# A change to a kernel

A Trainium2 kernel in raw Bass. Each change is traced through the code before it is run; then its result is given, and at the end why.

## The inputs

The reference program's inputs, by name, type and shape:

~~~text
x: float32 [16, 128, 256]
ctx_2048: float32 [16, 128, 256]
mask_BxSx4224_bf0: bool [16, 128, 528]
L0_xattn_wq: float32 [256, 256]
L0_xattn_wk: float32 [256, 256]
L0_xattn_wv: float32 [256, 256]
L0_xattn_wo: float32 [256, 256]
L0_ffn_wa: float32 [256, 16]
L0_ffn_rg: float32 [16, 256, 128]
L0_ffn_rgb: float32 [16, 128]
L0_ffn_rw1: float32 [16, 256, 128]
L0_ffn_rb1: float32 [16, 128]
L0_ffn_rw2: float32 [16, 128, 256]
L0_ffn_rb2: float32 [16, 256]
L0_ffn_sg: float32 [2, 256, 128]
L0_ffn_sgb: float32 [2, 128]
L0_ffn_sw1: float32 [2, 256, 128]
L0_ffn_sb1: float32 [2, 128]
L0_ffn_sw2: float32 [2, 128, 256]
L0_ffn_sb2: float32 [2, 256]
L1_xattn_Wq: float32 [128, 128]
L1_xattn_bq: float32 [128]
L1_xattn_Wk: float32 [32, 128]
L1_xattn_bk: float32 [32]
L1_xattn_Wv: float32 [32, 128]
L1_xattn_bv: float32 [32]
L1_xattn_Wo: float32 [128, 128]
L1_xattn_bo: float32 [128]
L1_ffn_W_up: float32 [1024, 256]
L1_ffn_W_gate: float32 [1024, 256]
L1_ffn_W_down: float32 [256, 1024]
~~~

## The kernel

This version passes the check below. Parts that the changes do not touch are left out, as marked.

~~~python
from contextlib import ExitStack
import numpy as np
import concourse.bass as bass
from concourse import mybir
ALU = mybir.AluOpType
ACT = mybir.ActivationFunctionType
AX = mybir.AxisListType
F32 = mybir.dt.float32
BF16 = mybir.dt.bfloat16
F16 = mybir.dt.float16
U32 = mybir.dt.uint32
I32 = mybir.dt.int32
P = 128
B = 16
D = 256
DB = D // P
GB = 4
NG = B // GB
TOK = GB * P
E = 16
ES = 18
F = 128
DE = 1024
EB = DE // P
H = 16
KV = 4
HD = P // H
T = D
TERMS = 3
ROWS = 48
X_SCALE = 1024.0
SPLIT_TOP = 8192.0
TINY = 1e-12
LN_EPS = 1e-5
QUANT_EPS = 1e-8
THIRDS = 3
ET = ES // THIRDS
CHUNKS = 3 * THIRDS
EW = 6 * D
BLOCKS = 2 * B + E
# ... lines 41 to 47 stand in the diff
LATE = SHARED_FIRST + PAIRS
AHEAD = 2
STARTS = 2 * NG + 3
OWNERS = STARTS + 7
TAILS = OWNERS + 4
QUARTERS = 4
LOADS = [u for u in UNITS if u[0] == "routed" or u[2] == 0]
XT_SLOTS = 6
WS_SLOTS = 4
YO_SLOTS = 3
def load_of(i):
    kind, n, _ = UNITS[i]
    return LOADS.index((kind, n, 0))
LAST_USER = {load_of(i): i for i in range(len(UNITS))}
def rows_in(l):
    return sum((16 if LOADS[k][0] == "shared" else 32) for k in range(l % XT_SLOTS, l + 1, XT_SLOTS))
def stage_of(what, i):
    if i >= LATE:
        return what + "5"
    return "downr" if what == "down" and UNITS[i][0] == "routed" else what
PAIRS_C = GB // 2
SPG = PAIRS_C * KV
DVE_SPLITS = (0, 1, 3)
STEPS = NG * SPG
def pauses(s):
    g, o = divmod(s, SPG)
    return o == SPG - 1 and 1 <= g <= NG - 2 or o == 0 and 2 <= g <= NG - 1
def scores():
    at, t = [], 0
    for s in range(STEPS + 2):
        room = 0 if pauses(s) else STEPS if s > STEPS else min(2, max(0, s - 2 - t))
        at.append(list(range(t, min(t + room, STEPS))))
        t += len(at[-1])
    return at
def front():
    p = [("rows0", 0), ("xt", 0), ("q", 0), ("rows0", 1), ("mags", 0), ("k", 0), ("mags", 1), ("mags", 2), ("s", 0), ("mags", 3)]
    mags = {(0, "v"): (4,), (0, "pt"): (5, 6), (0, "q"): (7, 8)}
    high = {(0, "kv1"): (0,), (1, "pt"): (1,), (1, "k"): (2,), (1, "kv1"): (3,), (2, "pt"): (4,), (2, "k"): (5,), (3, "pt"): (6,),
            (3, "route"): (7,)}
    sent = {(2, "pt"): (0,), (2, "k"): (1, 2), (2, "kv1"): (3,), (3, "pt"): (4,), (3, "at"): (5,), (3, "gates"): (6,),
            (3, "split_keys"): (7,)}
    for g in range(NG):
        later = [("xt", g + 1)] if g + 1 < NG else []
        later += [("v", g), ("pt", g)]
        later += [("q", g + 1)] if g + 1 < NG else []
        later += [("xt2", g - 1)] if g else []
        later += [("at", g)]
        later += [("k", g + 1)] if g + 1 < NG else []
        later += [("scales",)] if g == 0 else []
        later += [("route", g - 1), ("gates", g - 1)] if g else []
        later += [("o", g)]
        later += [("rows0", g + 2)] if g + 2 < NG else []
        later += [("s", g + 1)] if g + 1 < NG else []
        ranked = [("rank", g - 1)] if g else []
        if g + 1 < NG:
            later += [("rows1", g), ("kv1", g), ("split_keys", g)] + ranked
        else:
            later += [("kv1", g)] + ranked + [("ahead", n) for n in range(AHEAD)] + [("rows1", g), ("split_keys", g)]
        later += [("spot", g - 1)] if g else []
        for piece in later:
            p += [piece] + [("mags", n) for n in mags.get((g, piece[0]), ())] + [("high", n) for n in high.get((g, piece[0]), ())]
# ... lines 109 to 124 stand in the diff
    for i in range(len(UNITS)):
        p += [("down", i)]
        if i + 2 < len(UNITS):
            p += [("hidden", i + 2)]
        p += [("evict", i)]
# ... lines 130 to 136 stand in the diff
    side = [[], [], [], []]
    if g == 0 and o in (2, 3):
        for k in range(2):
            side[2 + k] += [("quant", 2, 2 * (o - 2) + k)]
    if g + 1 < NG:
        t = GB * (g + 1)
        if o == 1:
            for n in range(GB):
                side[n] += [("combine", t + n)]
            side[2] += [("rows2", t // 2)]
        if o == 2:
            side[0] += [("rows2", t // 2 + 1)]
        if o == 3:
            side[0] += [("keys", g + 1)]
            side[1] += [("q1", t)]
            side[2] += [("q1r", t)]
            side[3] += [("q1", t + 1)]
        if o == 4:
            side[0] += [("q1r", t + 1)]
            side[1] += [("q1", t + 2)]
            side[2] += [("q1r", t + 2)]
            side[3] += [("q1", t + 3)]
        if o == 5:
            side[0] += [("q1r", t + 3)]
            side[3] += [("gather", 2 * g + 4), ("gather", 2 * g + 5)] if g + 2 < NG else []
    if g:
        n = 2 * (g - 1)
        if o == 0:
            side[3] += [("inv", n)]
        if o == 1:
            side[3] += [("nd", n)]
        if o == 2 and g < NG:
            side[1] += [("o1", n)]
            side[2] += [("o1s", n)]
        if o == 4:
            side[1] += [("inv", n + 1)]
        if o == 5:
            side[1] += [("nd", n + 1)]
        if o == 6:
            side[1] += [("o1", n + 1)]
            side[2] += [("o1s", n + 1)]
            side[3] += [("rows4", g - 1)]
    if pauses(s):
        if o:
            e = EB * (g - 1)
            side[0] += [("xt4", g - 1)]
            side[1] += [("ffn", e)]
            side[2] += [("ffn", e + 1), ("prod", e), ("ffn", e + 2)]
            side[3] += [("prod", e + 1), ("ffn", e + 3), ("prod", e + 2)]
        else:
            e = EB * (g - 2)
            side[0] += [("ffn", e + 4), ("prod", e + 3), ("ffn", e + 5)]
            side[1] += [("prod", e + 4), ("ffn", e + 6), ("prod", e + 5)]
            side[2] += [("ffn", e + 7), ("prod", e + 6), ("prod", e + 7)]
            side[3] += [("down4", 2 * g - 4), ("down4", 2 * g - 3), ("down4s", g - 2)]
    return side
def attention():
    p, flushed, last = [], set(), -1
    for s, steps in enumerate(scores()):
        going, side = s < STEPS, around(s)
        tiles = [(t, k) for t in steps for k in range(4)]
        each = len(tiles) // 4
        for n in range(4):
            if n == 1 and s % 2 == 0 and 0 < s <= STEPS:
                p += [("mt", s // 2 - 1)]
            if going:
                p += [("max", KV * s + n)]
            for t, k in tiles[each * n:each * n + each]:
                behind = t > 0 and t - 1 not in flushed
                if behind and k % 2 == 0:
                    p += [("pv", 2 * (t - 1) + k // 2)]
                p += [("st", 4 * t + k)]
                if behind and k == 2:
                    p += [("take", t - 1)]
                last = t
            if pauses(s) and n < 2 and last not in flushed:
                p += [("pv", 2 * last + n)]
                if n:
                    p += [("take", last)]
                    flushed.add(last)
# ... lines 217 to 233 left out
def tiles_of(piece):
# ... lines 235 to 241 left out
    if what in ("route", "rank", "turned", "total"):
# ... lines 243 to 245 left out
    if what == "blocks":
# ... lines 247 to 249 left out
    if what == "ahead" or what == "hidden" and n >= AHEAD:
        parts = 2 if UNITS[n][0] == "routed" else 1
        return [(stage_of(m, n), n, "st" if n >= LATE else "main", 1, parts) for m in ("gate", "up")]
    if what == "down":
        return [(stage_of("down", n), n, "st" if n >= LATE else "main", 1, 1)]
    if what == "ct":
        return [("ct", n, "main", 1, 1)]
    if what == "tails":
        return [("tails5", n, "st", 1, 2)]
    if what == "wsum":
        return [("wsum5", n, "st", 1, 1)]
    if what == "q1":
        return [("q1", n, "max", 1, 2)]
# ... lines 263 to 279 left out
class Ring:
    def __init__(self):
        self.bank, self.full, self.empty, self.parts, self.after, self.counter = {}, {}, {}, {}, {}, {}
        owner, at, filled, emptied = {}, dict.fromkeys(RINGS, 0), {}, {}
        for piece in PIECES:
            for stage, n, ring, size, parts in tiles_of(piece):
# ... lines 286 to 289 left out
                filled[counter] = filled.get(counter, 0) + 1
                emptied[stage] = emptied.get(stage, 0) + parts
# ... lines 292 to 310 left out
def build(nc, a):
    with ExitStack() as ctx:
# ... lines 313 to 324 left out
        raw = part(wqkvo, 0, 2048)
# ... lines 326 to 345 left out
        wsum, wscale, half, ffn_c = sb("wsum", [P, 3, 2]), sb("wscale", [P, 3]), sb("half", [P, 3, 2]), sb("ffn_c", [P, 4])
        stats = [sb(f"stats{n}", [P, B, 6]) for n in range(2)]
        mv = [sb(f"mv{n}", [P, B, 2]) for n in range(2)]
        var = [sb(f"var{n}", [P, B]) for n in range(2)]
        rstd = [sb(f"rstd{n}", [P, B]) for n in range(2)]
        nmax, rsum, rinv = sb("nmax", [P, B]), sb("rsum", [P, B]), sb("rinv", [P, B])
# ... lines 352 to 355 left out
        topw = sb("topw", [P, B, 2])
        hot = sb("hot", [P, B, 2, E])
        comb = sb("comb", [P, B, ES])
        cnt, cnt_sum = sb("cnt", [P, B, E], BF16), sb("cnt_sum", [P, E])
        cum = sb("cum", [P, NG + 1, E], BF16)
        places = sb("places", [P, B, E])
        spotf, spot = sb("spotf", [P, 2 * GB]), sb("spot", [P, 2 * B], U32)
        moved = sb("moved", [P, E])
        posf, pos = sb("posf", [P, 2 * B]), sb("pos", [P, 2 * B], U32)
        need, blocks_of, blocks_row = sb("need", [E, E]), sb("blocks_of", [E, 1]), sb("blocks_row", [E, E])
        total = sb("total", [E, 1])
# ... lines 367 to 371 left out
        Vs = sb("Vs", [P, B * 2 * KV * (HD + 1) + 32 - HD - 1])
# ... lines 373 to 375 left out
        acc = sb("acc", [P, B, D])
        xrow = sb("xrow", [P, 4096])
        rows = part(xrow, 0, 4096, F16).rearrange("p (b k) -> p b k", b=B)
# ... lines 379 to 397 left out
        XT = [part(RS, 512 * k, 512, F16).rearrange("p (c n) -> p c n", c=4) for k in range(XT_SLOTS)]
# ... lines 399 to 403 left out
        ranks_by_choice = part(RS, 7168, 512).rearrange("p (n e) -> p n e", n=2 * B)
        late_places = part(RS, 7680, 256).rearrange("p (b e) -> p b e", b=B)
# ... lines 406 to 425 left out
        xd = nc.dram_tensor("rows_scratch", [B * P, 2 * D], F16, kind="Internal").ap()
# ... lines 427 to 429 left out
        qd = nc.dram_tensor("q_scratch", [B, TERMS, P, T], BF16, kind="Internal").ap()
        ud = nc.dram_tensor("inv_scratch", [B // 2, KV, KV, 2, T], F32, kind="Internal").ap()
# ... lines 432 to 448 left out
        xt_in = sems("xt_in", XT_SLOTS)
# ... lines 450 to 492 left out
        def _(sp):
# ... lines 494 to 504 left out
                experts = slice(third * ET, (third + 1) * ET)
                w = a[("wg", "wu", "w2")[m]][experts]
                if m == 2:
                    sp.dma_start(W_raw[:, experts, m, :], w.rearrange("e f d -> f e d")).then_inc(w_chunk[c], 16)
                else:
                    for d in range(DB):
                        sp.dma_start(W_raw[:, experts, m, d * F:(d + 1) * F],
                                     w[:, d * P:(d + 1) * P, :].rearrange("e p f -> p e f")).then_inc(w_chunk[c], 16)
            load_x(0)
            for dst, src in ((wq0, "wq0"), (wk0, "wk0")):
                sp.dma_start(dst, a[src].rearrange("(b p) e -> p b e", p=P)).then_inc(w_attn0, 16)
            load_ctxT(0)
            load_x(1)
            for dst, src in ((wv0, "wv0"), (wo0, "wo0")):
                sp.dma_start(dst, a[src].rearrange("(b p) e -> p b e", p=P)).then_inc(w_attn0v, 16)
            load_ctx(0)
            sp.dma_start(gb[:], a["gb"]).then_inc(w_small, 16)
            sp.dma_start(ub[:], a["ub"]).then_inc(w_small, 16)
            load_chunk(6)
            load_ctxT(1)
            for dst, src in ((wk1, "wk1"), (wk1r, "wk1r"), (wv1, "wv1"), (bk1, "bk1"), (rope, "rope")):
                sp.dma_start(dst[:], a[src]).then_inc(w_small, 16)
            sp.dma_start(bv1[:], a["bv1"].broadcast_to([P, KV * HD])).then_inc(w_small, 16)
            load_chunk(7)
            load_ctx(1)
            load_x(2)
            load_chunk(8)
            load_x(3)
            sp.dma_start(wa[:], a["wa"].rearrange("(b p) e -> p b e", p=P)).then_inc(w_small, 16)
            sp.dma_start(b2[:], a["b2"]).then_inc(w_small, 16)
            sp.dma_start(iota_e[:], a["iota"].broadcast_to([P, E])).then_inc(w_small, 16)
            for c in range(3):
                load_chunk(c)
            from_rows = {}
            def load_rows(l):
                kind, n, _ = LOADS[l]
                slot = l % XT_SLOTS
                if l >= XT_SLOTS:
                    last = LAST_USER[l - XT_SLOTS]
                    sp.wait_ge(*full(stage_of("up", last), last))
                if kind == "shared":
                    sp.wait_ge(xd_stored[n // 2], 16)
                    sp.dma_start_transpose(XT[slot], xd[2 * P * n:2 * P * (n + 1), :]).then_inc(xt_in[slot], 16)
                    return
                if n == 0:
                    sp.wait_ge(xs_zeroed, 16)
                    sp.wait_ge(scattered, 16 * 2 * B)
                    sp.wait_ge(*empty("blocks", 0, 2))
                if n % 2 == 0:
                    _, from_rows[n] = nc.values_load_multi_w_load_instructions(
                        from_of[0:1, 2 * n:2 * n + 4], engines=[mybir.EngineType.SP], min_val=0, max_val=E * REGION - P,
                        skip_runtime_bounds_check_because="a block ends in its expert's region and begins there or in the zeros ahead of it; it is 0 where no expert holds it")
                for b in range(2):
                    first = from_rows[n - n % 2][2 * (n % 2) + b]
                    sp.dma_start_transpose(XT[slot][:, :, b * P:(b + 1) * P], xs[bass.ds(first, P), :]).then_inc(xt_in[slot], 16)
            def first_routed_rows():
                for l in range(SHARED_FIRST // 2, SHARED_FIRST // 2 + XT_SLOTS):
                    load_rows(l)
            def load_raw(n):
                if n:
                    sp.wait_ge(tern_done, QUARTERS * n)
                else:
                    sp.wait_ge(*full("o", B // 2 - 1))
                sp.dma_start(raw, a[("wup", "wgate", "wdown")[n]]).then_inc(raw_in, 16)
            def at(g):
                if g + 2 < NG:
                    sp.wait_ge(*full("s", 2 * g + 1))
                    load_ctxT(g + 2)
                if g == 0:
                    for c in range(3, 6):
                        load_chunk(c)
                    for dst, src in ((wq1, "wq1"), (wq1r, "wq1r"), (bq1, "bq1"), (bo1, "bo1")):
                        sp.dma_start(dst[:], a[src]).then_inc(w_queries, 16)
                    for q in range(KV):
                        sp.dma_start(wo1[32 * q:32 * q + 32, :], a["wo1"].rearrange("(r q h) e -> q r h e", r=HD, q=KV)[q])\
                            .then_inc(w_queries, 16)
                if g == 1:
                    sp.wait_ge(zeroed, 4)
                    sp.dma_start(xs.rearrange("(e r) k -> r e k", e=E)[0:P], part(zero, 0, 256, F16).rearrange("p (o k) -> p o k", o=1)
                                 .broadcast_to([P, E, 2 * D])).then_inc(xs_zeroed, 16)
# ... lines 585 to 591 stand in the diff
                    sp.wait_ge(*full("at", 2 * g + 1))
                    load_ctx(g + 2)
                sp.wait_ge(row_lo, g + 1)
                sp.dma_start(xd[TOK * g:TOK * (g + 1), :].rearrange("(n p) k -> p n k", p=P), rows[:, GB * g:GB * g + GB, :])\
                    .then_inc(xd_stored[g], 16)
                sp.wait_ge(k_split, g + 1)
# ... lines 598 to 604 stand in the diff
                if kind == "routed":
                    sp.wait_ge(*empty("downr", i))
                    sp.dma_start(ys[2 * P * n:2 * P * (n + 1), :].rearrange("(b p) k -> p b k", p=P), yo[:, n % YO_SLOTS, :, :])\
                        .then_inc(y_stored[n % YO_SLOTS], 16)
            def keys(g):
                sp.wait_ge(k_stored[g], 16)
                if g >= 2:
                    sp.wait_ge(*full("st", 4 * (SPG * (g - 1) - 1) + 3))
                elif g:
                    sp.wait_ge(k_split, NG)
                else:
                    sp.wait_ge(w_low, 2 * CHUNKS)
                if g:
                    sp.wait_ge(*full("smax", 64 * (g - 1)))
                for i in range(2):
                    if g < 2:
                        at = 64 * i + ROWS
                        sp.dma_start(KS[g][at:at + 2, :, :, :].rearrange("r b h (x k) -> r (b h x) k", k=P),
                                     ones[0:2, :].rearrange("p (o k) -> p o k", o=1).broadcast_to([2, PAIRS_C * KV * T // P, P]))\
                            .then_inc(k_stacked, 16)
                    for r, term in enumerate((0, 0, 0, 1, 1, 2)):
                        sp.dma_start(KS[g % 2][64 * i + 8 * r:64 * i + 8 * r + 8, :, :, :].rearrange("d b h k -> d b (h k)"),
                                     kd[g, term].rearrange("(b i) d h k -> i d b (h k)", i=2)[i]).then_inc(k_stacked, 16)
            def q1(n):
                g, j = divmod(n, GB)
                i, p = j % 2, j // 2
                sp.wait_ge(q_split[i], n // 2 + 1)
                if g >= 2:
                    sp.wait_ge(*full("st", 4 * (SPG * (g - 1) - 1) + 3))
                if g:
                    sp.wait_ge(*full("smax", 64 * (g - 1) + 32 * p))
                if n == 0:
                    for k in range(NG):
                        sp.wait_ge(xd_stored[k], 16)
                if g == 0:
                    for r, term in enumerate((0, 1, 2, 0, 1, 0)):
                        at = 64 * i + HD * r
                        sp.dma_start(QS[0][at:at + HD, p, :, :].rearrange("r h k -> r (h k)"), qsplit[:, j, term, :])\
                            .then_inc(q_stacked[j], 16)
                else:
                    sp.dma_start(qd[n].rearrange("t p k -> p t k"), qsplit[:, j, :, :]).then_inc(q_stored[i], 16)
                    if i:
                        stacked_queries(n - 1)
                        stacked_queries(n)
            def stacked_queries(n):
                g, j = divmod(n, GB)
                i, p = j % 2, j // 2
                sp.wait_ge(q_stored[i], 16 * ((n - GB) // 2 + 1))
                flat = qd[n].rearrange("t (d h) k -> (t d) (h k)", h=H)
                for r0, count in ((0, 3), (3, 2), (5, 1)):
                    at = 64 * i + HD * r0
                    sp.dma_start(QS[g % 2][at:at + HD * count, p, :, :].rearrange("r h k -> r (h k)"), flat[0:HD * count])\
                        .then_inc(q_stacked[j], 16)
            def take(t):
                if t % KV != KV - 1:
                    return
                g, p = divmod(t // KV, PAIRS_C)
                sp.wait_ge(*empty("pv", t))
                for q in range(KV):
                    sp.dma_start(inv[32 * q:32 * q + 32, p, :], U[p][32 * q + HD:32 * q + HD + 1, :, :, :].rearrange("r h i k -> r (h i k)"))\
                        .then_inc(sums_in[p], 16)
                if g:
                    sp.wait_ge(*full("o1", 2 * (g - 1) + p))
                for q in range(KV):
                    sp.dma_start(num[32 * q:32 * q + 32, 2 * p:2 * p + 2, :].rearrange("r i k -> r (i k)"),
                                 U[p][32 * q:32 * q + HD, :, :, :].rearrange("r h i k -> r (h i k)")).then_inc(nd_in[p], 16)
            def inverses(n):
                g, p = divmod(n, PAIRS_C)
                sp.wait_ge(den_inv, n + 1)
                sp.dma_start(ud[n].rearrange("q h i (c k) -> (q h i c) k", k=64), inv[:, p, :]).then_inc(inv_stored, 16)
                sp.wait_ge(inv_stored, 16 * (n + 1))
                if g:
                    sp.wait_ge(normed, 2 * (n - 2) + 2)
                for q in range(KV):
                    sp.dma_start(den[32 * q:32 * q + 32, 2 * p:2 * p + 2, :].rearrange("r i k -> r (i k)"),
                                 ud[n, q].rearrange("(o h) i k -> o h (i k)", o=1).broadcast_to([HD, KV, 2 * T])).then_inc(nd_in[p], 16)
            def down4(g):
                sp.wait_ge(*empty("down4", 2 * g + 1))
                sp.dma_start(a["out"][GB * g:GB * g + GB].rearrange("b s d -> s b d"), acc[:, GB * g:GB * g + GB, :]).then_inc(stored, 16)
            does = dict(at=at, split_keys=split_keys, rowsin=first_routed_rows, raw=load_raw, down=down, evict=evict, keys=keys, q1r=q1, take=take,
# ... lines 685 to 690 left out
        def _(pool):
# ... lines 692 to 762 left out
            def gather(n):
# ... lines 764 to 769 left out
                for t in (2 * n, 2 * n + 1):
                    for k in range(2):
                        pool.indirect_dma_start(yk[:, t % GB, k, :], None, ys, bass.IndirectOffsetOnAxis(pos[:, 2 * t + k:2 * t + k + 1], 0))\
                            .then_inc(y_back[n % 2], 16)
            def rows2(n):
# ... lines 775 to 787 left out
            def q1(n):
                if n not in DVE_SPLITS:
                    pool.wait_ge(*empty("q1", n))
# ... lines 791 to 799 left out
            does = dict(rows0=rows0, rows1=rows1, split_keys=split_keys, scales=scales, high=high, scatter=scatter, gather=gather,
                        rows2=rows2, nd=nd, q1r=q1, rows4=rows4, ffn=ffn)
# ... lines 802 to 807 left out
        def _(act):
# ... lines 809 to 854 left out
            def hidden(i):
# ... lines 856 to 862 left out
                for b in range(RING.parts[gate, i]):
                    at = slice(0, 2 * P) if kind == "shared" else slice(b * P, (b + 1) * P)
                    if kind == "routed" and n == 0:
                        act.wait_ge(*empty("blocks", 0))
# ... lines 867 to 882 left out
            def ct(g):
                act.wait_ge(*full("ct", g))
# ... lines 885 to 890 left out
                act.activation(combT[g % 2], tile("ct", g)[0:ES, :], ACT.Copy, scale=fac[0:ES, 5:6]).then_inc(emptied["ct"], 1)
            def magnitudes(n):
                act.wait_ge(raw_in, 16 * (n + 1))
                act.activation(tern[n][:], raw, ACT.Abs, accum_out=wsum[:, n, 0:1]).then_inc(abs_sums, 1)
# ... lines 895 to 942 left out
            does = dict(xt=xt, q=q, s=s, at=at, rows1=rows1, xt2=xt2, route=route, high=high, hidden=hidden, split=split,
                        evict=evict, ct=ct, abs=magnitudes, st=st, take=take, stack=stack, xt4=xt4, ffn=ffn)
# ... lines 945 to 948 left out
        def _(pe):
# ... lines 950 to 1070 left out
            def turned():
                room("turned", 0)
                pe.wait_ge(scale_step, SCALE_STEPS)
                for n, x in enumerate((gb, ubs)):
                    i = pe.transpose(tile("turned", 0)[0:ES, n * P:(n + 1) * P], x[:], ident[:])
                done(i, "turned")
            def totals():
                room("total", 0)
                done(mm(tile("total", 0)[0:E, 0:1], cum[:, NG, :], ones[:, 0:1]), "total")
# ... lines 1080 to 1084 left out
            def blocks():
                room("blocks", 0)
                pe.wait_ge(sort_step, OWNERS)
                pe.wait_ge(*empty("turned", 0))
                mm(tile("blocks", 0)[0:1, 2 * BLOCKS:3 * BLOCKS], expert_row[:], owner[:])
                mm(tile("blocks", 0)[0:1, 3 * BLOCKS:4 * BLOCKS], ones16[:, 0:1], held[:])
                for n in range(2):
                    i = mm(tile("blocks", 0)[:, n * BLOCKS:(n + 1) * BLOCKS], biasT[0:E, n * P:(n + 1) * P], owner[:])
                done(i, "blocks")
            def tails():
# ... lines 1095 to 1097 left out
            def ahead(i):
                kind, n, e = UNITS[i]
                slot = load_of(i) % XT_SLOTS
# ... lines 1101 to 1124 left out
            def down(i):
# ... lines 1126 to 1130 left out
                if biased:
                    pe.wait_ge(*empty("ct", n // 2))
# ... lines 1133 to 1141 left out
            def ct(g):
                room("ct", g)
# ... lines 1144 to 1146 left out
                for j in range(GB):
                    i = pe.transpose(tile("ct", g)[0:ES, j * P:(j + 1) * P], comb[:, GB * g + j, :], ident[:])
                done(i, "ct")
            def totals_of_weights(n):
                room("wsum5", n)
                pe.wait_ge(abs_sums, n + 1)
                done(mm(tile("wsum5", n)[:, 0:1], ones_f[:], wsum[:, n, 0:1]), "wsum5")
            def q1(n):
                g, j = divmod(n, GB)
                room("q1", n)
# ... lines 1157 to 1159 left out
                for r, w in enumerate((wq1, wq1r)):
                    i = mm(tile("q1", n)[:, r * T:(r + 1) * T], w[:], xn3[:, j, :])
                done(i, "q1")
# ... lines 1163 to 1247 left out
            does = dict(xt=xt, q=q, k=k, s=s, v=v, pt=pt, at=at, o=o, kv1=kv1, xt2=xt2, route=route, rank=rank, turned=turned,
                        total=totals, starts=starts, blocks=blocks, tails=tails, ahead=ahead, hidden=hidden, down=down, ct=ct, wsum=totals_of_weights, q1=q1,
# ... lines 1250 to 1255 left out
        def _(dve):
# ... lines 1257 to 1358 left out
            def kv1(g):
# ... lines 1360 to 1369 left out
                values = Vs[:, 0:B * 2 * KV * (HD + 1)].rearrange("p (n h c) -> p n h c", h=KV, c=HD + 1)
# ... lines 1371 to 1430 left out
            def turned():
                dve.wait_ge(*full("turned", 0))
                dve.wait_ge(base_sum, NG)
                dve.tensor_copy(biasT, tile("turned", 0)[0:ES, 0:2 * P]).then_inc(emptied["turned"], 1)
            def totals():
                dve.wait_ge(*full("total", 0))
                dve.tensor_copy(total[:], tile("total", 0)[0:E, 0:1]).then_inc(emptied["total"], 1)
                dve.wait_ge(*empty("total", 0))
                sort(STARTS - 2, dve.tensor_scalar(need[:], iota_e[0:E, :], float(P), total[:, 0:1], ALU.mult, ALU.is_lt))
                sort(STARTS - 1, dve.tensor_reduce(blocks_of[:], need[:], AX.X, ALU.add))
                dve.tensor_scalar(blocks_row[:], below16[:], blocks_of[:, 0:1], float(P), ALU.mult, ALU.mult).then_inc(sort_step, 1)
            def starts():
# ... lines 1443 to 1452 left out
                sort(STARTS + 6, dve.tensor_scalar(held[:], held[:], total[:, 0:1], lift[:, 0:1], ALU.min, ALU.add))
                dve.tensor_tensor(held[:], held[:], owner[:], ALU.mult).then_inc(sort_step, 1)
            def tails():
# ... lines 1456 to 1458 left out
                sort(OWNERS + 2, dve.scalar_tensor_tensor(out=tail[:, 1:2], in0=blocks_of[:], scalar=float(P), in1=total[:], op0=ALU.mult,
# ... lines 1460 to 1462 left out
            def positions():
# ... lines 1464 to 1466 left out
                thrown, shift = (tile("tails5", 0)[:, E * k:E * (k + 1)].rearrange("p (o e) -> p o e", o=1).broadcast_to([P, B, E])
# ... lines 1468 to 1471 left out
                dve.tensor_tensor(places[:], places[:], moved[:].rearrange("p (o e) -> p o e", o=1).broadcast_to([P, B, E]), ALU.add)\
# ... lines 1473 to 1476 left out
                sort(TAILS + 3, dve.tensor_tensor(ranks_by_choice.rearrange("p (b k) e -> p b k e", k=2), hot[:],
                                                  places[:].rearrange("p b (o e) -> p b o e", o=1).broadcast_to([P, B, 2, E]), ALU.mult))
                sort(TAILS + 4, dve.tensor_reduce(posf[:], ranks_by_choice, AX.X, ALU.add))
                dve.tensor_copy(pos[:], posf[:]).then_inc(placed, 1)
            def blocks():
                dve.wait_ge(*full("blocks", 0))
                dve.tensor_copy(row_of[:], tile("blocks", 0)[0:1, 2 * BLOCKS:3 * BLOCKS]).then_inc(emptied["blocks"], 1)
                dve.tensor_copy(from_of[:], tile("blocks", 0)[0:1, 3 * BLOCKS:4 * BLOCKS]).then_inc(emptied["blocks"], 1)
                dve.tensor_copy(bias_of[:], tile("blocks", 0)[:, 0:2 * BLOCKS]).then_inc(emptied["blocks"], 1)
# ... lines 1486 to 1500 left out
            def copy_weights(n):
                if n % 2 == 0:
                    if n == 0:
                        dve.wait_ge(*empty("blocks", 0, 1))
# ... lines 1505 to 1510 left out
                if n >= WS_SLOTS:
                    dve.wait_ge(*full("downr", SHARED_FIRST + n - WS_SLOTS))
# ... lines 1513 to 1542 left out
            def quant(n, k):
# ... lines 1544 to 1551 left out
                step(dve.tensor_scalar(tpos[:, some], raw[:, some], half[:, n, 0:1], None, ALU.is_gt))
                dve.scalar_tensor_tensor(out=tern[n][:, some], in0=raw[:, some], scalar=half[:, n, 1:2], in1=tpos[:, some], op0=ALU.is_lt,
# ... lines 1554 to 1568 left out
            def combine(t):
# ... lines 1570 to 1584 left out
            def rows2(n):
# ... lines 1586 to 1589 left out
            def q1(n):
                g, j = divmod(n, GB)
                dve.wait_ge(*full("q1", n))
                if n >= 2:
                    dve.wait_ge(q_step[n % 2], 4 * (n // 2) - 3)
                for r in range(2):
                    dve.scalar_tensor_tensor(out=qr[:, r, j % 2, :], in0=tile("q1", n)[:, r * T:(r + 1) * T], scalar=bq1[:, r:r + 1],
                                             in1=rope[:, r, :], op0=ALU.add, op1=ALU.mult).then_inc(emptied["q1"], 1)
                if n in DVE_SPLITS:
                    dve.wait_ge(*empty("q1", n))
# ... lines 1600 to 1657 left out
            does = dict(rows0=rows0, k=k, s=s, v=v, pt=pt, o=o, rows1=rows1, mags=magnitudes, scales=scales, kv1=kv1, gates=gates,
                        spot=spots, turned=turned, total=totals, starts=starts, blocks=blocks, tails=tails, pos=positions, hidden=hidden, split=split,
                        evict=evict, wsum=total_of_weights, quant=quant, combine=combine, rows2=rows2, q1r=q1, max=maxima, mt=mt, inv=inverses, o1s=o1, rows4=rows4,
# ... lines 1661 to 1664 left out
def layouts(i):
# ... lines 1666 to 1668 left out
    turned = np.roll(heads, -(HD // 2), axis=1).T.reshape(-1)
# ... lines 1670 to 1676 left out
    return {
        "x": f(i["x"]), "ctx": f(i["ctx_2048"]),
        "ctxT": f(i["ctx_2048"].transpose(0, 2, 1).reshape(B, DB, P, P)),
# ... lines 1680 to 1685 left out
        "wq1": f(Wq[by_d].T), "wq1r": f(Wq[turned].T), "wk1": f(Wk[k_by_d].T), "wk1r": f(Wk[k_turned].T), "wv1": f(Wv.T),
        "bq1": f(np.stack([bq[by_d], bq[turned]], axis=1)),
# ... lines 1688 to 1693 left out
def kernel(**inputs):
# ... lines 1695 to 1699 left out
    aps["out"] = nc.dram_tensor("out", (B, P, D), F32, kind="ExternalOutput").ap()
# ... lines 1701 to 1703 left out
~~~

## The check

Each version is built for the chip and then run in the instruction-level simulator with its race detector on. The run must end, and the outputs must be finite and agree with the reference within bounds. A version can fail by a data race, a semaphore race, a deadlock, NaN or inf, wrong values, a read of memory that it has not written, or a refusal by the build. The simulator fills memory that was never written with NaN and refuses most reads of bytes that still belong to an earlier tile.

## Change 1, to the kernel above

~~~diff
--- before.py
+++ after.py
@@ -41,7 +41,7 @@
 PAIRS = BLOCKS // 2
 SLOTS = BLOCKS * P
 REGION = (B + 1) * P
-SHARED_FIRST = 10
+SHARED_FIRST = B
 UNITS = [("shared", n // 2, n % 2) for n in range(SHARED_FIRST)]
 UNITS += [("routed", n, 0) for n in range(PAIRS)]
 UNITS += [("shared", n // 2, n % 2) for n in range(SHARED_FIRST, B)]
@@ -109,16 +109,12 @@
             p += [("scatter", t) for t in sent.get((g, piece[0]), ())]
     return p
 def experts():
-    among = {0: [("turned",), ("total",)], 1: [("starts",), ("keys", 0)], 2: [("blocks",), ("rowsin",)], 3: [("ct", 1)], 4: [("abs", 0)], 5: [("wsum", 0)], 6: [("ct", 2), ("tails",)],
-             7: [("pos",)], 18: [("raw", 1)], 20: [("abs", 1), ("ct", 3)], 22: [("wsum", 1)], 30: [("raw", 2)]}
+    among = {0: [("turned",), ("total",)], 1: [("starts",), ("keys", 0)], 2: [("blocks",)], 3: [("rowsin",), ("ct", 1)], 4: [("abs", 0)],
+             5: [("wsum", 0)], 6: [("ct", 2), ("tails",)], 7: [("pos",)], 10: [("ct", 3)], 24: [("raw", 1)], 26: [("abs", 1)],
+             28: [("wsum", 1)], 36: [("raw", 2)]}
     for k in range(QUARTERS):
-        among[12 + 2 * k] = [("quant", 0, k)] + among.get(12 + 2 * k, [])
-        among[24 + 2 * k] = [("quant", 1, k)] + among.get(24 + 2 * k, [])
-    among[LATE - 1] = [("gather", 0), ("abs", 2)]
-    among[LATE] = [("wsum", 2)]
-    among[LATE + 2] = [("combine", 0), ("combine", 1), ("rows2", 0), ("gather", 1)]
-    among[LATE + 3] = [("q1", 0), ("q1", 1), ("q1r", 0), ("q1r", 1)]
-    among[LATE + 4] = [("combine", 2), ("combine", 3), ("rows2", 1)]
+        among[18 + 2 * k] = [("quant", 0, k)] + among.get(18 + 2 * k, [])
+        among[30 + 2 * k] = [("quant", 1, k)] + among.get(30 + 2 * k, [])
     p = [("xt2", 3), ("route", 3), ("gates", 3), ("rank", 3), ("hidden", 0), ("split", 0), ("spot", 3),
          ("hidden", 1), ("split", 1), ("raw", 0), ("scatter", 8), ("high", 8)]
     p += [("scatter", t) for t in range(9, B)] + [("ct", 0)]
@@ -130,7 +126,9 @@
         if i + 2 < len(UNITS):
             p += [("split", i + 2)]
         p += among.get(i, [])
-    p += [("q1", 2), ("q1", 3), ("q1r", 2), ("q1r", 3), ("gather", 2), ("gather", 3)]
+    p += [("gather", 0), ("abs", 2), ("wsum", 2), ("combine", 0), ("combine", 1), ("rows2", 0), ("gather", 1), ("q1", 0), ("q1", 1),
+          ("q1r", 0), ("q1r", 1), ("combine", 2), ("combine", 3), ("rows2", 1), ("q1", 2), ("q1", 3), ("q1r", 2), ("q1r", 3),
+          ("gather", 2), ("gather", 3)]
     return p
 def around(s):
     g, o = divmod(s, SPG)
@@ -585,7 +583,7 @@
             def split_keys(g):
                 if g == NG - 1:
                     sp.wait_ge(*full("at", 2 * g + 1))
-                    for l in range(SHARED_FIRST // 2):
+                    for l in range(XT_SLOTS):
                         load_rows(l)
                 if g + 2 < NG:
                     sp.wait_ge(*full("v1", g))
@@ -598,7 +596,7 @@
                 sp.dma_start(kd[g].rearrange("t b d h k -> (b d h) t k"), ksplit[:, g % 2, :, :]).then_inc(k_stored[g], 16)
             def down(i):
                 for l, user in LAST_USER.items():
-                    if user == i and i >= SHARED_FIRST and l + XT_SLOTS < len(LOADS):
+                    if user == i and (i >= SHARED_FIRST or l + XT_SLOTS < SHARED_FIRST // 2) and l + XT_SLOTS < len(LOADS):
                         load_rows(l + XT_SLOTS)
             def evict(i):
                 kind, n, _ = UNITS[i]
~~~

### Trace

1. The hunks in order.
- Hunk 1: `SHARED_FIRST` goes from 10 to 16. This alters `UNITS`, `LATE`, `LOADS`, `LAST_USER` and the stage names.
- Hunk 2: `experts()` moves `rowsin` to index 3 and `ct 3` to 10. The `quant`, `raw`, `abs` and `wsum` pieces shift by 6, and the LATE entries go.
- Hunk 3: those entries return as a straight tail after the loop.
- Hunk 4: `split_keys(3)` loads six XT slots instead of `SHARED_FIRST // 2` = 5.
- Hunk 5: SP's `down` may also refill for shared units where `l + 6 < 8`.

2. Constants. BLOCKS = 48 and PAIRS = 24. UNITS is 16 shared, then 24 routed, then an empty range, so 40 as before. LATE = 40, so `i >= LATE` is never true, and stages `gate5`, `up5` and `down5` no longer arise. LOADS has 8 shared entries (0..7) and 24 routed (8..31), 32 in all. LAST_USER[l] = 2l+1 for l < 8, and l+8 for l >= 8.

3. Is each load issued exactly once, in order? `split_keys(3)` issues 0..5. `down(1)` has l=0, and 6 < 8, so it issues 6. `down(3)` has l=1 and issues 7. `down(5)` gives 8 < 8, false, and nothing is issued. `first_routed_rows` covers range(8, 14). `down(16)` has l=8 and issues 14; `down(33)` has l=25 and issues 31; `down(34)` gives 32 < 32, false. The set is complete and without repeats.

4. Can the six early loads block SP? Load l has n = l and waits `xd_stored[n // 2]`. For l=5 that is `xd_stored[2]`, whose store `split_keys(2)` issued. The store for group 3 comes after this loop in the same function, but only n=6 or 7 would need it. The last n is 5, so PE at `ahead` 0 and 1 receives its rows.

5. Is load 7 placed before SP blocks in `rowsin`? `rowsin` now sits in among[3], appended after `down` 3 and `evict` 3, so `down(3)` has already issued load 7. Had it stayed at index 2, `rowsin` would wait for `up` 15, which needs load 7. The new position excludes that cycle.

6. SP inside `rowsin`: load 8 (slot 2) waits `up` 5; 9 waits `up` 7; 10 waits `up` 9; 11 (slot 5) waits `up` 11; 12 (slot 0, previous load 6) waits `up` 13; 13 (slot 1, previous load 7) waits `up` 15. Unit 12 needs load 6 and unit 14 needs load 7, both issued earlier. `hidden` 15 comes at i=13 and depends on none of loads 8..13. `hidden` 16 at i=14 needs load 8 only. `down(16)` then waits `up` 16, which needs load 8. No ring of waits forms. No shared unit in 4..15 needs a visible SP piece: `evict` acts only for `routed`.

7. Routed preconditions. Load 8 has n=0 and waits `xs_zeroed`, `scattered` 16·32 and `empty("blocks", 0, 2)`. `blocks` stands at index 2, ahead of `rowsin`, and scatters 8..15 stand before the unit loop. `from_rows` is filled at n=0, 2 and 4, then by load 14 (n=6) and so on; odd n reads the even entry just made.

8. Semaphore counts. Slot 0 receives loads 0 (16), 6 (16), 12 (32). `rows_in` adds 16 per shared and 32 per routed: 16, 32, 64. Load 6 waits `full` of `up` 1, after PE consumed load 0, so increments of two owners of a slot do not overlap. The Trainium skill warns that two DMAs in flight on one semaphore can satisfy a wait early. Here the only two in flight are halves of one load, and 32 is the full sum. The transposes all come from SP, hence one stream.

9. XT slot 5 is written earlier than before: RS words 2560..3071 at `split_keys(3)` rather than at `rowsin`. Does an earlier tenant still use them? The visible guard is `sp.wait_ge(*full("at", 2 * g + 1))`, `at` 7. It already covered slots 0..4, up to word 2559. The RS layout in lines 379 to 406 is not printed apart from XT, `ranks_by_choice` (7168..) and `late_places` (7680..), neither of which meets slot 5. Whether another tenant starts at word 2560 cannot be read, so this remains the riskiest access.

10. The raw buffer. `quant` 0 runs at 18, 20, 22, 24, and among[24] is `[("quant",0,3), ("raw",1)]`. `load_raw(1)` waits `tern_done` 4, so the load follows all four quarters. Then `abs` 1 at 26, `wsum` 1 at 28, `quant` 1 at 30..36, and among[36] ends with `raw` 2, waiting for 8. The highest key, 36, is below 40, so no piece is dropped. `abs` 2 and `wsum` 2 follow in the tail, and `quant` 2 stays in `around`.

11. The bias tiles. Shared unit i belongs to group i//4, so `down` 13 needs `ct` 3, now at index 10; left at 20, PE would wait in `down` 13 for a later piece of its own. `ct` 2 at 6 precedes `down` 8, and `ct` 1 at 3 precedes `down` 4. `ct` 3 overwrites `combT[1]`, read by units 5 and 7, both before 10. ACT's wait for those readers lies in lines 885 to 890, not printed; the reader units exist under the same numbers and stage `down` as before.

12. PSUM rings. Late units no longer take `st` tiles; `tails5` and `wsum5` still do, and Ring rebuilds owners from PIECES. `wsum` 0 at 5, `tails` at 6, `wsum` 1 at 28 and `wsum` 2 in the tail preserve their order. Copying weights waits `full("downr", SHARED_FIRST + n - 4)`: n=4 gives unit 16, the first routed one, so it is right; n=23 gives 35, also routed.

13. The tail. `gather` 0 follows unit 39, the last routed one, as it formerly followed 33. `combine` 0 and 1 come before `rows2` 0 and `gather` 1, `combine` 2 and 3 after `gather` 1, and `gather` 2 and 3 last, so the gathers that reuse `yk` slots t % 4 are listed after their combines. `q1` and `q1r` keep their relative order. Shared results in `acc` for batches 10..15 are ready earlier than before. Combine's waits are unseen, and whether some unseen line names `up5` or `down5` literally cannot be told; no visible line does.

14. Weighing. Coverage of loads, the SP blocking order, `ct` 3 ahead of `down` 13 and the raw-buffer order all hold, and each moved index matches the new dependency. No certain fault appears. The riskiest access is the early transpose into XT slot 5, guarded by `full("at", 7)`; a data race there is the main alternative. The forecast is a pass.

Verdict before the run: it passes the check (chance of passing: 82 in 100).

### Result

The version passed the check. It also gave the right result on a Trainium2 chip.

## Why change 1 passed

A near version deadlocked:

~~~text
DeadlockException: Deadlock detected!
simulate(): machine quiescent with 5 timeline(s) still parked — deadlock:
  Core 0: SP waits for PE, PE waits for SP.
  Core 0: SP is stuck at I-10011 (FusedRegOps, just before kernel.py:557): filled_tiles (Sem109) is 137 and must be >= 142. PE I-3919 (Matmult, kernel.py:951) would add 1, but comes 6 instructions after I-3913, where PE is stuck; 78 more instructions would add to it.
  Core 0: PE is stuck at I-3913 (EventSemaphore, just before kernel.py:951): xt_in1 (Sem207) is 16 and must be >= 32. SP I-254 (DmaTransposeAnt, kernel.py:557) would add 16, but comes 1 instruction after I-10011, where SP is stuck; 8 more instructions would add to it.
[cut]
~~~

From that version to this one:

~~~diff
--- before.py
+++ after.py
@@ -110,5 +110,5 @@
     return p
 def experts():
-    among = {0: [("turned",), ("total",)], 1: [("starts",), ("keys", 0)], 2: [("blocks",), ("rowsin",)], 3: [("ct", 1)], 4: [("abs", 0)],
+    among = {0: [("turned",), ("total",)], 1: [("starts",), ("keys", 0)], 2: [("blocks",)], 3: [("rowsin",), ("ct", 1)], 4: [("abs", 0)],
              5: [("wsum", 0)], 6: [("ct", 2), ("tails",)], 7: [("pos",)], 10: [("ct", 3)], 24: [("raw", 1)], 26: [("abs", 1)],
              28: [("wsum", 1)], 36: [("raw", 2)]}
~~~

Raising `SHARED_FIRST` to 16 gives eight shared loads, one more pair than the six XT slots hold. `split_keys(3)` issues loads 0..5. SP's `down(1)` and `down(3)` then issue 6 and 7 through the new clause `l + XT_SLOTS < SHARED_FIRST // 2`.

The weak place is `rowsin`, which runs loads 8..13 in one stretch. Load 13 uses slot 1 and executes `sp.wait_ge(*full(stage_of("up", last), last))` with `last = LAST_USER[7]` = 15. Units 14 and 15 read load 7, so load 7 must already be on SP's queue. The entry `3: [("rowsin",), ("ct", 1)]` ensures this, because `among` is appended after `down` 3. The waits for `up` 5 through 15 can then all be met, since units 4..15 need no later SP load.

With `rowsin` at index 2, the near run stops at that point. PE has `xt_in1` at 16, which is load 1, and needs 32, which is load 7. SP waits for 142 filled tiles just ahead of a transpose that would add to `xt_in1`. That identifies load 13 as the likely one: its two transposes, load 7, and two each for loads 19, 25 and 31 make the nine increments in the message. The deciding rule comes from the code: SP's list is in order, so a load must precede any wait on its own consumers.

The trace in hindsight. The forecast was right. Step 5 decided it, with the counts of steps 3 and 6: it named the cycle through `up` 15 and load 7 that the near run shows.

Step 1 is false where it says "The `quant`, `raw`, `abs` and `wsum` pieces shift by 6": `abs` 0 stays at 4, `wsum` 0 at 5 and `raw` 0 before the loop, while `abs` 2 and `wsum` 2 move to the tail. Step 10 has the right places.

Steps 9, 11 and 13 left doubts on unprinted lines: the RS tenants, ACT's wait before `combT`, and literal late stage names. The pass shows no race or build fault from them in the simulator; those lines remain unprinted.

To carry over. When more loads are spread over a fixed set of slots, list the loads in the issuing queue's order and check that each one stands before every wait on the unit that consumes it, above all where one piece issues a whole batch of later loads.
